# A change to a kernel

A Trainium2 kernel in Tile for eight cores. Each change is traced through the code before it is run; then its result is given, and at the end why.

## The inputs

From the reference program:

~~~python
kernel_name = 'mk_seq_postln_d1_jaxref_r8_65ff3b'
~~~

The reference program's inputs, by name, type and shape, before any split over the cores:

~~~text
L0_attn_hidden_states: bfloat16 [2, 1024, 128]
L0_attn_Wq: bfloat16 [128, 128]
L0_attn_bq: bfloat16 [128]
L0_attn_Wk: bfloat16 [128, 128]
L0_attn_bk: bfloat16 [128]
L0_attn_Wv: bfloat16 [128, 128]
L0_attn_bv: bfloat16 [128]
L0_ffn_ln1_g: bfloat16 [128]
L0_ffn_ln1_b: bfloat16 [128]
L0_ffn_ln2_g: bfloat16 [128]
L0_ffn_ln2_b: bfloat16 [128]
L0_ffn_wq: bfloat16 [128, 128]
L0_ffn_bq: bfloat16 [128]
L0_ffn_wk: bfloat16 [128, 128]
L0_ffn_bk: bfloat16 [128]
L0_ffn_wv: bfloat16 [128, 128]
L0_ffn_bv: bfloat16 [128]
L0_ffn_wo: bfloat16 [128, 128]
L0_ffn_bo: bfloat16 [128]
L0_ffn_gate_w: bfloat16 [128, 8]
L0_ffn_gate_b: bfloat16 [8]
L0_ffn_w1: bfloat16 [8, 128, 512]
L0_ffn_b1: bfloat16 [8, 512]
L0_ffn_w2: bfloat16 [8, 512, 128]
L0_ffn_b2: bfloat16 [8, 128]
~~~

## The kernel

This version passes the check below. Parts that the changes do not touch are left out, as marked.

~~~python
import contextlib
import math
import concourse.bass as bass
from concourse import mybir
BF = mybir.dt.bfloat16
F16 = mybir.dt.float16
F32 = mybir.dt.float32
I32 = mybir.dt.int32
U32 = mybir.dt.uint32
ACT = mybir.ActivationFunctionType
OP = mybir.AluOpType
AX = mybir.AxisListType
ENG = mybir.EngineType
EPS = 1e-5
# ... lines 15 to 22 stand in the diff
    return {"L0_attn_hidden_states": ("core_a", None, None)}
def redo_with_row_max(tc, ins, out, w, j4, b4):
    nc = tc.nc
    ident, colb, xg = w["ident"], w["colb"], w["xg"]
    with (
        tc.sbuf_pool(name="r_const", bufs=1) as cp,
        tc.sbuf_pool(name="r_work", bufs=2) as wp,
        tc.psum_pool(name="r_S", bufs=1) as psS,
        tc.psum_pool(name="r_T", bufs=1) as psT,
        tc.psum_pool(name="r_M", bufs=2) as psM,
    ):
        f32 = lambda shape, name: cp.tile(shape, F32, name="r_" + name)
        tmp = lambda shape, name: wp.tile(shape, F32, tag=name, name="r_" + name)
# ... lines 36 to 58 left out
        io = lambda t, pat, base: nc.gpsimd.iota(
            t, pattern=pat, base=base, channel_multiplier=0, allow_small_or_imprecise_dtypes=True
# ... lines 61 to 65 left out
        for t in (row, key):
            c = tmp([128, 8, 16], "edge")
            nc.vector.tensor_scalar(c[:], t[:], -1.0, 15.0, op0=OP.mult, op1=OP.add)
            nc.vector.tensor_tensor(out=t[:], in0=t[:], in1=c[:], op=OP.mult)
        nc.vector.tensor_tensor(out=dist[:], in0=dist[:], in1=dist[:], op=OP.mult)
        nc.vector.tensor_scalar(dist[:], dist[:], 1.5, None, op0=OP.is_gt)
        nc.vector.tensor_tensor(out=dist[:], in0=dist[:], in1=row[:], op=OP.mult)
        nc.vector.tensor_tensor(out=dist[:], in0=dist[:], in1=key[:], op=OP.mult)
        nc.vector.tensor_scalar(dist[:], dist[:], 0.5, -1e30, op0=OP.is_gt, op1=OP.mult)
# ... lines 75 to 77 left out
        pt = psT.tile([128, 2048], BF, tag="t", name="r_t")
        for c in range(8):
            nc.tensor.transpose(pt[:, c * 128 : c * 128 + 128], xg[:, c, :], ident[:])
        nc.vector.tensor_copy(
            XT[:].rearrange("k (p c) -> k c p", c=8), pt[:, 0:1024].rearrange("k (c p) -> k c p", p=128)
        )
        pt = psT.tile([128, 2048], BF, tag="t", name="r_t")
        for i in range(3):
            nc.tensor.transpose(pt[:, i * 128 : i * 128 + 128], w["wqkv"][:, i, :], ident[:])
        nc.vector.tensor_copy(WT[:].rearrange("k i f -> k (i f)"), pt[:, 0:384])
        def queries(t, wq, bias, src):
# ... lines 89 to 91 left out
            nc.vector.tensor_scalar(q[:], p[:, 0:128], bias, None, op0=OP.add)
            for h in range(16):
                nc.vector.tensor_scalar(Qm[:, t, h, :], q[:], hm[:, h : h + 1], None, op0=OP.mult)
        def attend(t, mask):
            o = tmp([128, 128], "o")
            for h in range(16):
# ... lines 98 to 102 left out
                if mask is None:
                    nc.vector.tensor_scalar(sm[:], s[:], SCALE, None, op0=OP.mult)
                else:
                    nc.vector.tensor_scalar(sm[:], s[:], SCALE, None, op0=OP.mult)
                    nc.vector.tensor_tensor(
                        out=sm[:].rearrange("p (b k) -> p b k", k=64), in0=sm[:].rearrange("p (b k) -> p b k", k=64),
                        in1=mask.unsqueeze(2).broadcast_to([128, 16, 64]), op=OP.add,
                    )
                mx = tmp([128, 1], "mx")
                nc.vector.tensor_reduce(out=mx[:], in_=sm[:], op=OP.max, axis=AX.X)
                nc.vector.tensor_scalar(mx[:], mx[:], -1.0, None, op0=OP.mult)
                p = tmp([128, 1024], "p")
                total = tmp([128, 1], "total")
                nc.scalar.activation(p[:], sm[:], ACT.Exp, bias=mx[:])
                nc.vector.tensor_reduce(out=total[:], in_=p[:], op=OP.add, axis=AX.X)
                ptr = psT.tile([128, 1024], F32, tag="t", name="r_tf")
# ... lines 119 to 130 left out
                nc.vector.tensor_scalar(o[:, h * 8 : h * 8 + 8], po[:, 0:8], rec[:], None, op0=OP.mult)
            return o
        def normalise(dst, y):
            st, mv, rs = tmp([128, 6], "st"), tmp([128, 2], "mv"), tmp([128, 1], "rs")
            nc.vector.bn_stats(st[:], y)
            nc.vector.bn_aggr(mv[:], st[:])
            nc.scalar.activation(rs[:], mv[:, 1:2], ACT.Ln, bias=eps[:])
            nc.scalar.activation(rs[:], rs[:], ACT.Exp, scale=-0.5)
            nc.vector.tensor_scalar(dst, y, mv[:, 0:1], rs[:], op0=OP.subtract, op1=OP.mult)
# ... lines 140 to 147 left out
        nc.vector.tensor_tensor(
            out=y[:], in0=res[:], in1=w["bvb"][:].unsqueeze(1).broadcast_to([128, 2, 128]), op=OP.add
        )
        x1 = f32([128, 2, 128], "x1")
        x2t = f32([128, 2, 128], "x2t")
        for t in range(2):
            queries(t, WT[:, 0, :], vcol(0), XT[:, bass.ds(j4 * 256 + t * 128, 128)])
        for i in range(2):
# ... lines 156 to 158 left out
            nc.vector.tensor_scalar(KT[:, sl], p[:], vcol(1), None, op0=OP.add)
# ... lines 160 to 165 left out
        for t in range(2):
            o = attend(t, mask[:, t, :])
            nc.vector.tensor_tensor(out=y[:, t, :], in0=y[:, t, :], in1=o[:], op=OP.add)
# ... lines 169 to 172 left out
            nc.vector.tensor_scalar(
                mine[:, t * 128 : t * 128 + 128], p[:, 0:128], vcol(2), vcol(3), op0=OP.mult, op1=OP.add
            )
        with tc.collective(
            replica_groups=[list(range(8))], shared_outs=[every[:], fin_all[:]], sems=2
        ) as cc:
# ... lines 179 to 184 left out
            for i in range(2):
# ... lines 186 to 188 left out
                nc.vector.tensor_scalar(KT[:, sl], p[:], vcol(5), None, op0=OP.add)
# ... lines 190 to 194 left out
            nc.vector.tensor_copy(bvc[:], vec[:, 8:9].broadcast_to([128, 128]))
# ... lines 196 to 198 left out
            nc.vector.tensor_tensor(out=bo2[:], in0=p[:, 0:128], in1=w["bob"][:], op=OP.add)
            vtf, B1C, b2f = f32([32, 128], "vtf"), f32([128, 32], "B1C"), f32([8, 128], "b2f")
            nc.vector.tensor_copy(vtf[:], w["vt"][:])
            nc.vector.tensor_copy(b2f[:], w["b2s"][:])
# ... lines 203 to 205 left out
            for t in range(2):
# ... lines 207 to 212 left out
                xt = x2t[:, t, :]
                nc.vector.tensor_tensor(out=xt, in0=p[:, 0:128], in1=bo2[:], op=OP.add)
                nc.vector.tensor_tensor(out=xt, in0=xt, in1=x1[:, t, :], op=OP.add)
# ... lines 216 to 219 left out
                nc.vector.tensor_scalar(h2[:], p[:, 0:128], vcol(6), vcol(7), op0=OP.mult, op1=OP.add)
                p = mm()
                nc.tensor.matmul(p[:, 0:8], h2[:], gwf[:], start=True, stop=True)
                lg, mx, oh = tmp([128, 8], "lg"), tmp([128, 8], "mx8"), tmp([128, 8], "oh")
                ix = wp.tile([128, 8], U32, tag="ix", name="r_ix")
                nc.vector.tensor_tensor(out=lg[:], in0=p[:, 0:8], in1=w["gb"][:], op=OP.add)
                nc.vector.max(mx[:], lg[:])
                nc.vector.max_index(ix[:], mx[:], lg[:])
                nc.vector.tensor_tensor(
                    out=oh[:], in0=w["iota"][:], in1=ix[:, 0:1].broadcast_to([128, 8]), op=OP.is_equal
                )
                p = transposed_rows = mm()
                nc.tensor.transpose(p[0:8, 0:128], oh[:], idf[:])
# ... lines 233 to 235 left out
                nc.tensor.matmul(p[:, 0:128], ohT[:], b2f[:], start=True, stop=True)
                acc = tmp([128, 128], "acc")
                nc.vector.tensor_tensor(out=acc[:], in0=p[:, 0:128], in1=xt, op=OP.add)
                nc.vector.tensor_tensor(out=acc[:], in0=acc[:], in1=x1[:, t, :], op=OP.add)
                for e in range(8):
# ... lines 241 to 252 left out
                    nc.vector.scalar_tensor_tensor(
                        out=acc[:], in0=p[:, 0:128], scalar=oh[:, e : e + 1], in1=acc[:], op0=OP.mult, op1=OP.add
                    )
                normalise(fin[:, t * 128 : t * 128 + 128], acc[:])
# ... lines 257 to 272 left out
def main_pass(tc, ins, out, cp):
# ... lines 274 to 277 left out
    AD = F16
    with (
        tc.sbuf_pool(name="work", bufs=2) as wp,
# ... lines 281 to 284 left out
    ):
# ... lines 286 to 298 left out
        nc.gpsimd.affine_select(
            out=ident[:], in_=ident[:], compare_op=OP.is_equal, fill=0.0, base=0,
            pattern=[[-1, 128]], channel_multiplier=1,
# ... lines 302 to 310 left out
        nc.gpsimd.affine_select(
            out=hm[:], in_=hm[:], compare_op=OP.is_ge, fill=0.0, base=0,
            pattern=[[-8, 16]], channel_multiplier=1,
        )
        nc.gpsimd.affine_select(
            out=hm[:], in_=hm[:], compare_op=OP.is_ge, fill=0.0, base=7,
            pattern=[[8, 16]], channel_multiplier=-1,
        )
        nc.gpsimd.dma_start(out=colb[:, 0:1], in_=A("bq")[:].unsqueeze(1))
        warm = cp.tile([128, 512], BF, name="warm")
        nc.vector.memset(warm[:], 0.0)
        pid = nc.partition_id()
        pw = psS.tile([128, 1024], F32, tag="S", name="pw")
        def keep_pe(k, tile=pw, n=512):
            for _ in range(k):
                nc.tensor.matmul(tile[:, 0:n], warm[:, 0:128], warm[:, 0:n], start=True, stop=True)
# ... lines 327 to 332 left out
        nc.sync.dma_start(out=bvb[:], in_=A("bv")[:].unsqueeze(0).broadcast_to([128, 128]))
        nc.sync.dma_start(out=xb[0:64, 1, :], in_=x2[bass.ds(j4 * 192 + 256, 64), :])
        for g, base in enumerate((0, 960, 64, 896)):
            nc.sync.dma_start(
                out=xb[64 + 16 * g : 80 + 16 * g, 1, :],
                in_=x2[base : base + 64, :].rearrange("(p c) f -> p c f", c=4)[:, bass.ds(j4, 1), :],
# ... lines 339 to 351 left out
        nc.sync.dma_start(out=bob[:], in_=Fn("bo")[:].unsqueeze(0).broadcast_to([128, 128]))
# ... lines 353 to 356 left out
        gb = cp.tile([128, 8], BF, name="gb")
        nc.sync.dma_start(out=gb[:], in_=Fn("gate_b")[:].unsqueeze(0).broadcast_to([128, 8]))
        b2s = cp.tile([8, 128], BF, name="b2s")
        nc.sync.dma_start(out=b2s[:], in_=Fn("b2")[:, :])
# ... lines 361 to 364 left out
        def load_experts():
            nc.vector.tensor_copy(w1s[:, 0, 0:1], mine[1][:, 0:1])
            nc.sync.dma_start(out=w1s[:], in_=Fn("w1").rearrange("e h f -> h e f"))
        def load_experts2():
            nc.vector.tensor_copy(w2s[:, 0, 0:1], every[0][:, 0, 0:1])
            nc.sync.dma_start(out=w2s[:], in_=Fn("w2").rearrange("e (c f) h -> f (e c) h", f=128))
# ... lines 371 to 378 left out
        nc.vector.tensor_reduce(out=hm4[:], in_=hm[:].rearrange("p (r a) -> p a r", a=4), op=OP.add, axis=AX.X)
        nc.vector.tensor_copy(HM4[:], hm4[:].unsqueeze(2).broadcast_to([128, 4, 128]))
        VEC = cp.tile([128, 9], F32, name="VEC")
        nc.gpsimd.tensor_copy(VEC[:, 0:1], colb[:, 0:1])
        nc.gpsimd.tensor_tensor(out=bqm[:], in0=hm4[:], in1=colb[:, 0:1].broadcast_to([128, 4]), op=OP.mult)
        HM = cp.tile([128, 16, 128], AD, name="HM")
        for h in (8, 12, 0, 4):
            nc.gpsimd.tensor_copy(HM[:, h : h + 4, :], hm[:, h : h + 4].unsqueeze(2).broadcast_to([128, 4, 128]))
# ... lines 387 to 390 left out
        iota = cp.tile([128, 8], U32, name="iota")
        nc.gpsimd.iota(iota[:], pattern=[[1, 8]], base=0, channel_multiplier=0)
# ... lines 393 to 410 left out
        pts = [
            psO.tile([128, 1024], BF, tag="O", name="pt0"),
            psO.tile([128, 1024], BF, tag="O", name="pt1"),
# ... lines 414 to 439 left out
        def mask_heads(dst, q, h0, h1):
            nc.vector.tensor_tensor(
                out=dst[:, h0:h1, :], in0=q.unsqueeze(1).broadcast_to([128, h1 - h0, 128]), in1=HM[:, h0:h1, :],
                op=OP.mult,
# ... lines 444 to 448 left out
        pqa = psO.tile([128, 512], F32, tag="O", name="pqa")
# ... lines 450 to 452 left out
        pkw = psO.tile([128, 512], F32, tag="O", name="pkw")
# ... lines 454 to 460 left out
        nc.vector.scalar_tensor_tensor(
            out=Qm4[:, 2:4, :], in0=pq[:, 0:128].unsqueeze(1).broadcast_to([128, 2, 128]), scalar=bq1,
            in1=HM4[:, 2:4, :], op0=OP.add, op1=OP.mult,
        )
        nc.scalar.copy(KW[:], pkw[:, 0:320])
        nc.vector.tensor_scalar(Qs[:, 0:192], pq[:, 0:192], bq1, None, op0=OP.add)
# ... lines 467 to 491 left out
        def qB():
# ... lines 493 to 498 left out
            nc.vector.tensor_scalar(Qs[:, 192:256], pq[:, 0:64], bq1, None, op0=OP.add)
# ... lines 500 to 509 left out
        def resid():
            nc.gpsimd.tensor_tensor(
                out=xbv[:], in0=xb[:], in1=bvb[:].unsqueeze(1).broadcast_to([128, 2, 128]), op=OP.add
# ... lines 513 to 516 left out
        def safe_count():
            cl = wp.tile([128, 4, 16], F32, tag="cl", name="cl")
            nc.vector.tensor_scalar(cl[:], chk[:], SUM_LO, SUM_HI, op0=OP.max, op1=OP.min)
            nc.vector.tensor_tensor(out=cl[:], in0=cl[:], in1=chk[:], op=OP.is_equal)
            with nc.allow_low_precision("a count up to 64"):
                nc.vector.tensor_reduce(out=fin[0][:, 128:129], in_=cl[:], op=OP.add, axis=AX.XY)
        def all_safe():
            pc = psM.tile([128, 512], F32, tag="m", name="pc")
            nc.tensor.matmul(pc[0:1, 0:8], ones[:], fin_all[0][:, :, 128], start=True, stop=True)
            tot = cp.tile([1, 1], F32, name="tot")
            nc.vector.tensor_reduce(out=tot[:], in_=pc[0:1, 0:8], op=OP.add, axis=AX.X)
            bad = cp.tile([1, 1], I32, name="bad")
            nc.vector.tensor_scalar(bad[:], tot[:], GOOD, None, op0=OP.not_equal)
            return nc.values_load(bad[:], min_val=0, max_val=1, skip_runtime_bounds_check_because="a comparison result")
        with tc.collective(
            replica_groups=[list(range(8))],
            shared_outs=[every[0][:], every[1][:], fin_all[0][:], fin_all[1][:]],
# ... lines 534 to 539 stand in the diff
                def S(self):
                    self.s = psS.tile([128, 1024], F32, tag="S", name="S")
                    self.pieces, calls = [], []
                    for k, unit in enumerate(self.pair):
                        off = 512 * k
                        for i, (vc, q0, nq, hs) in enumerate(unit):
                            n = len(hs) * nq
                            calls.append((i, k, vc, q0, nq, hs, off, n))
                            self.pieces.append((off, nq, vc, q0, hs))
                            off += n
                        self.width = off
                    for (i, k, vc, q0, nq, hs, off, n) in sorted(calls):
                        nc.tensor.matmul(
                            self.s[:, off : off + n], *self.KQ(vc, hs, q0, nq), start=True, stop=True,
                        )
                def E(self):
                    self.p = pp.tile([128, 1024], BF, tag="P", name="P")
                    w = self.width
                    nc.scalar.activation(self.p[:, 0:w], self.s[:, 0:w], ACT.Exp, bias=self.shift, scale=SCALE)
                def F(self):
# ... lines 560 to 565 stand in the diff
                            for r in range(4):
                                nc.tensor.matmul(
                                    O[:, 16 + 4 * r : 20 + 4 * r, :], self.p[:, off + r * 128 : off + r * 128 + 128],
                                    V1[:, vc, 4 * r : 4 * r + 4, :], start=False, stop=(vc == 6), skip_group_check=True,
                                )
                            continue
                        for a, h in enumerate(hs):
                            n = sset.get(h, 0) + nq
                            first = not sset
                            sset[h] = n
                            nc.tensor.matmul(
                                O[q0 : q0 + nq, h, :], self.p[:, off + a * nq : off + (a + 1) * nq], self.V(vc, h),
                                start=first, stop=(n == self.tot), skip_group_check=True,
                            )
            def s1_jobs(t):
                u = []
                hsr = [list(range(4 * r, 4 * r + 4)) for r in range(4)]
                if t == 0:
                    for c in (0, 8, 9):
# ... lines 585 to 595 stand in the diff
                if vc == 8:
                    nc.gpsimd.memset(v[0:64, :, 64:128], 0.0)
                elif vc == 9:
                    nc.gpsimd.memset(v[64:128, :, 0:64], 0.0)
                return vc >= 8
            def fixB(P, off, nq, vc, hs):
                if vc == 7:
                    v = P[:, off : off + 256].rearrange("p (h q) -> p h q", h=4)
                    nc.gpsimd.memset(v[:, :, 32:48], 0.0)
                return vc == 7
            nofix = lambda *a: False
            def rstd(var, name, scale=None, act=False):
                rs = wp.tile([128, 1], F32, tag="rs" + name, name="rs")
                if act:
                    nc.scalar.activation(rs[:], var, ACT.Ln, bias=epst[:])
                    nc.scalar.activation(rs[:], rs[:], ACT.Exp, scale=-0.5)
                    return rs
                ve = wp.tile([128, 1], F32, tag="ve" + name, name="ve")
                if scale is None:
                    nc.vector.tensor_scalar(ve[:], var, EPS, None, op0=OP.add)
                else:
                    nc.vector.tensor_scalar(ve[:], var, scale, EPS * EPS, op0=OP.mult, op1=OP.add)
                nc.gpsimd.tensor_tensor(out=rs[:], in0=ve[:], in1=mhalf[:], op=OP.pow)
                return rs
            def stats(y):
                st = wp.tile([128, 6], F32, tag="st", name="st")
                nc.vector.bn_stats(st[:], y)
                mv = wp.tile([128, 2], F32, tag="mv", name="mv")
                nc.vector.bn_aggr(mv[:], st[:])
                return mv[:, 0:1], mv[:, 1:2]
            def normed(O, k, dst):
                rec = wp.tile([128, 16], F32, tag="rec", name="rec")
                nc.vector.reciprocal(rec[:], O[:, 0:16, 8])
                nc.vector.tensor_tensor(
                    out=dst.rearrange("p (h d) -> p h d", d=8), in0=O[:, 0:16, 0:8],
                    in1=rec[:].unsqueeze(2).broadcast_to([128, 16, 8]), op=OP.mult,
                )
                nc.vector.tensor_copy(chk[:, k, :], O[:, 0:16, 8])
            og = cp.tile([128, 16, 9], F32, name="og")
            def take_diag():
                nc.vector.tensor_copy(og[:], OT["1", 1][:, 16:32, :])
            def add_diag():
                for a in range(4):
                    nc.tensor.matmul(
                        OT["1", 1][64:96, a:16:4, :], identf[:, 32 * a : 32 * a + 32],
                        og[:].rearrange("p (r a) d -> p r a d", a=4)[:, :, a, :], start=False, stop=False,
                        skip_group_check=True,
# ... lines 643 to 646 left out
            class Fin1:
                def __init__(self, t):
                    self.t = t
                def a(self, O):
                    t = self.t
                    self.y = y = wp.tile([128, 128], F32, tag="y", name="y")
                    normed(O, t, y[:])
                    nc.vector.tensor_tensor(out=y[:], in0=y[:], in1=xbv[:, t, :], op=OP.add)
                    self.m, self.v = stats(y[:])
                    rs = rstd(self.v, "a", 1.0 + EPS)
                    self.z = wp.tile([128, 128], AD, tag="z", name="z")
                    nc.vector.tensor_scalar(self.z[:], y[:], self.m, rs[:], op0=OP.subtract, op1=OP.mult)
                def b(self):
                    t = self.t
                    pz = psM.tile([128, 1024], AD, tag="m", name="pz")
                    nc.tensor.transpose(pz[:, 0:128], self.z[:], ident16[:])
                    nc.vector.tensor_scalar(mine[t][:], pz[:, 0:128], g1, b1l, op0=OP.mult, op1=OP.add)
                    inc = cc.remote_dma_broadcast_einops(
                        every[t][:], mine[t][:], remote_sem=cc.sems[t], repeat="R p f -> S p R f"
                    )
                    cc.wait_inc(cc.sems[t], inc, acquire=[every[t][:]])
                def c(self):
                    t = self.t
                    pq = psM.tile([128, 512], F32, tag="m", name="pq2")
                    nc.tensor.matmul(pq[:, 0:128], w2x[:, 0, :], mine[t][:], start=True, stop=True)
                    q2 = wp.tile([128, 128], AD, tag="q2", name="q2")
                    nc.vector.tensor_scalar(q2[:], pq[:, 0:128], bq2, None, op0=OP.add)
                    mask_heads(Q2m[:, t], q2[:], 0, 8)
                    mask_heads(Q2m[:, t], q2[:], 8, 16)
                def x1(self):
                    rs1 = rstd(self.v, "b")
                    nc.vector.tensor_scalar(
                        x1[:, self.t, :], self.y[:], self.m, rs1[:], op0=OP.subtract, op1=OP.mult
                    )
                def d(self):
                    t = self.t
                    pk = psM.tile([128, 512], F32, tag="m", name="pk3")
                    nc.tensor.matmul(pk[:], w2x[:, 1, :], every[t][:, bass.ds(b4, 4), :], start=True, stop=True)
                    nc.vector.tensor_copy(K2T[:, t, 0:128], pk[:, 0:128])
                    nc.vector.tensor_copy(K2T[:, t, 128:512], pk[:, 128:512])
# ... lines 687 to 690 left out
                        nc.tensor.matmul(
                            pv[:, s * 128 : s * 128 + 128], every[t][:, bass.ds(b4 + s, 1), :], w2x[:, 2, :],
                            start=True, stop=True,
                        )
                    nc.vector.tensor_copy(V2[:, 4 * t : 4 * t + 4, :, 0:8], r4(pv[:]))
            bo2 = cp.tile([128, 128], F32, name="bo2")
            bvc = cp.tile([128, 128], BF, name="bvc")
            B1C = cp.tile([128, 32], F32, name="B1C")
            NB1 = cp.tile([128, 32], F32, name="NB1")
            B1b = cp.tile([128, 32], BF, name="B1b")
            bw = cp.tile([128, 8], AD, name="bw")
            b2f = [cp.tile([128, 128], AD, name=f"b2f{t}") for t in range(2)]
            for t in range(2):
# ... lines 704 to 716 stand in the diff
                nc.tensor.matmul(pb[:, 0:128], bvc[:], w2x[:, 3, :], start=True, stop=True)
                nc.vector.tensor_tensor(out=bo2[:], in0=pb[:, 0:128], in1=bob[:], op=OP.add)
                pt = psM.tile([128, 1024], BF, tag="m", name="ptv")
                nc.tensor.transpose(pt[:, 0:32], vt[:], ident[0:32, 0:32])
                nc.vector.tensor_copy(B1C[:], pt[:, 0:32])
                nc.vector.tensor_scalar(NB1[:], B1C[:], -1.0, None, op0=OP.mult)
                nc.vector.tensor_copy(B1b[:], pt[:, 0:32])
            fold = {}
            def fold1(e):
                if e == 0:
                    fold["p"] = psM.tile([128, 512], F32, tag="m", name="pf")
                pf = fold["p"]
                for c in range(4):
                    i = e * 4 + c
                    nc.tensor.matmul(
                        pf[:, e : e + 1], w2s[:, i, :], B1b[:, i : i + 1], start=(c == 0), stop=(c == 3),
                    )
                if e == 7:
                    nc.vector.tensor_copy(bw[:], pf[:, 0:8])
# ... lines 736 to 749 stand in the diff
                    normed(O, 2 + t, self.on[:])
                def pre(self):
                    self.x1b = wp.tile([128, 128], F32, tag="x1b", name="x1b")
                    nc.gpsimd.tensor_tensor(out=self.x1b[:], in0=x1[:, self.t, :], in1=bo2[:], op=OP.add)
                def b(self):
                    pz = psM.tile([128, 1024], AD, tag="m", name="pzo")
                    nc.tensor.transpose(pz[:, 0:128], self.on[:], ident16[:])
                    self.onT = wp.tile([128, 128], AD, tag="onT", name="onT")
                    nc.vector.tensor_copy(self.onT[:], pz[:, 0:128])
                def c(self):
                    po = psM.tile([128, 512], F32, tag="m", name="po")
# ... lines 761 to 768 stand in the diff
                    nc.gpsimd.tensor_tensor(out=self.acc0[:], in0=self.x2t[:], in1=x1[:, self.t, :], op=OP.add)
                def d(self):
                    pz = psM.tile([128, 1024], AD, tag="m", name="pz2")
                    nc.tensor.transpose(pz[:, 0:128], self.z[:], ident16[:])
                    self.h2 = wp.tile([128, 128], AD, tag="h2", name="h2")
                    nc.vector.tensor_scalar(self.h2[:], pz[:, 0:128], g2, b2l, op0=OP.mult, op1=OP.add)
# ... lines 775 to 796 stand in the diff
                        nc.tensor.matmul(
# ... lines 798 to 805 stand in the diff
                    else:
                        nc.vector.tensor_tensor(
                            out=mid[:].rearrange("p (c q) -> p c q", c=4),
                            in0=pm[:].rearrange("p (c q) -> p c q", c=4),
# ... lines 810 to 815 stand in the diff
                    self.ohT = wp.tile([8, 128], AD, tag="ohT", name="ohT")
                    nc.vector.tensor_copy(self.ohT[:], pz[0:8, 0:128])
                def gate3(self):
                    pbb = psO.tile([128, 512], F32, tag="O", name="pbb")
                    nc.tensor.matmul(pbb[:, 0:128], self.ohT[:], b2f[self.t][0:8, :], start=True, stop=True)
# ... lines 821 to 847 stand in the diff
                        fin_all[t][:], fin[t][:], remote_sem=cc.sems[2 + t], repeat="R p f -> S p R f"
                    )
                    cc.wait_inc(cc.sems[2 + t], inc, acquire=[fin_all[t][:]])
            OT = {}
            def O1(t):
                def get():
                    if ("1", t) not in OT:
                        OT["1", t] = psO.tile([128, 16 + 16 * t, 9], F32, tag="O", name=f"O1{t}")
                    return OT["1", t]
                return get
            def O2(t):
                def get():
                    if ("2", t) not in OT:
                        OT["2", t] = psO.tile([128, 16, 9], F32, tag="O", name=f"O2{t}")
                    return OT["2", t]
                return get
            def kq(K, Q):
                return lambda vc, hs, q0, nq: (K(vc, slice(0, 128)), Q[:, hs[0] : hs[0] + len(hs), q0 : q0 + nq])
            def kq_rows(K, Q):
                def get(vc, hs, q0, nq):
                    rows = slice(hs[0] * 8, hs[0] * 8 + 32)
# ... lines 869 to 872 left out
                    return KC[rows, :]
                if vc >= 8:
                    lo = {8: 0, 9: 128, 10: 192}[vc]
                    return KW[rows, lo : lo + 128]
                return KT[rows, vc * 128 : vc * 128 + 128]
            V1f = lambda vc, h: V1[:, vc, h, :]
            K2f = lambda vc, rows: K2T[rows, vc // 4, (vc % 4) * 128 : (vc % 4) * 128 + 128]
            V2f = lambda vc, h: V2[:, vc, h, :]
            jobs = []
            for t in range(2):
                ss = {}
                tot = 384 if t == 0 else 128 + 128 + 112
# ... lines 885 to 890 stand in the diff
            n1 = len(jobs)
            s2 = []
            for t in range(2):
                ss = {}
                us = [[(vc, 0, 128, list(range(4 * r, 4 * r + 4)))] for vc in range(8) for r in range(4)]
                s2 += [
                    Job(us[i : i + 2], kq(K2f, Q2m[:, t]), O2(t), V2f, -SHIFT2, nofix, 1024, ss)
                    for i in range(0, 32, 2)
                ]
            jobs += s2[0:8] + s2[16 : 16 + COVER] + s2[8:16] + s2[16 + COVER :]
            n = len(jobs)
            nA2 = n1 + 16 + COVER
            f1 = [Fin1(t) for t in range(2)]
            tl = [Tail(0, False), Tail(1, True)]
            fill, pre = {}, {}
            before = lambda i, f: pre.setdefault(i, []).append(f)
            at = lambda i, f: fill.setdefault(i, []).append(f)
            at(0, qB)
            at(1, lambda: vB([1, 2, 3, 4]))
            at(2, lambda: vB([5, 6, 7, 10]))
            at(2, resid)
# ... lines 912 to 926 stand in the diff
            at(s + 3, f1[1].b)
            at(s + 4, f1[1].c)
            at(s + 6, f1[1].d)
            at(s + 7, f1[1].e)
            at(s + 3, load_experts)
            at(s + 8, f1[1].x1)
            at(s + 9, biases)
            at(s + 10, tl[0].pre)
            at(s + 10, tl[1].pre)
            for e in range(8):
                at(s + 10 + e // 2, lambda e=e: fold1(e))
            at(s + 15, fold2)
            s = nA2 - 1
            t0 = tl[0]
# ... lines 941 to 957 stand in the diff
            jobs[1].E()
            pwo = psO.tile([128, 512], F32, tag="O", name="pwo")
            keep_pe(2, pwo)
            vA()
            keep_pe(1, pwo)
            pend = []
            for i in range(n):
                if i + 2 < n:
                    jobs[i + 2].S()
                    jobs[i + 2].E()
                for f in pre.get(i, []):
                    f()
                for j in pend:
                    j.PV()
                pend = []
                if jobs[i].F():
                    pend.append(jobs[i])
                else:
                    jobs[i].PV()
                for f in fill.get(i, []):
                    f()
            spool.close()
            mids = lambda b: out[b, 128:896, :].rearrange("(j p) f -> p j f", p=192)
            with tc.psum_pool(name="psT", bufs=4) as psT:
                t1 = tl[1]
                def keep_warm(k):
# ... lines 984 to 1006 stand in the diff
                t1.fin2()
                flag = all_safe()
            for b in range(2):
# ... lines 1010 to 1016 stand in the diff
                )
        kept = dict(
            ident=ident, hm=hm, colb=colb, xg=xg, w2x=w2x, gw=gw, w1s=w1s, w2s=w2s, wqkv=wqkv, bvb=bvb, bob=bob,
            vt=vt, b2s=b2s, gb=gb, iota=iota, j4=j4, b4=b4,
        )
    return flag, kept
~~~

## The check

Each version is built for the chip and then run in the instruction-level simulator with its race detector on. The run must end, and the outputs must be finite and agree with the reference within bounds. A version can fail by a data race, a semaphore race, a deadlock, NaN or inf, wrong values, a read of memory that it has not written, or a refusal by the build. The simulator fills memory that was never written with NaN and refuses most reads of bytes that still belong to an earlier tile. Tile gives a tile its slot at its first write; tiles of one tag take their slots in the order in which the code first writes them, while other ready work may be reordered; a deadlock over slots is found when the kernel is built.

## Change 1, to the kernel above

~~~diff
--- before.py
+++ after.py
@@ -15,8 +15,8 @@
 SCALE = 1.0 / math.sqrt(8.0)
 SHIFT2 = 50.0
 FW = (130, 128)
-ROWS, COVER = 2, 1
-ACT_E = (0, 2, 3, 5, 7)
+ROWS, COVER = 2, 2
+ACT_E = ((4, 5, 6, 7), (0, 2, 3, 5, 7))
 SUM_LO, SUM_HI = 1e-26, 1e30
 GOOD = 8.0 * 128 * 64
 def input_shard_spec():
@@ -534,6 +534,7 @@
             sems=4,
         ) as cc:
             class Job:
+                clear = None
                 def __init__(self, pair, KQ, O, V, shift, fix, tot, sset):
                     self.pair, self.KQ, self.O, self.V = pair, KQ, O, V
                     self.shift, self.fix, self.tot, self.sset = shift, fix, tot, sset
@@ -560,6 +561,9 @@
                     return any([self.fix(self.p, off, nq, vc, hs) for (off, nq, vc, q0, hs) in self.pieces])
                 def PV(self):
                     O, sset = self.O(), self.sset
+                    if self.clear is not None:
+                        nc.tensor.matmul(O[:], warm[:, 0:128], warm[:, 0:288], start=True, stop=False, skip_group_check=True)
+                        sset["zero"] = 0
                     for (off, nq, vc, q0, hs) in self.pieces:
                         if len(hs) == 16:
                             assert sset
@@ -585,11 +589,11 @@
                         u += [[(c, 0, 128, hs)] for hs in hsr]
                     u = u[0:2] + u[4:12] + u[2:4]
                 else:
-                    u += [[(0, 0, 128, hs)] for hs in hsr]
-                    u += [[(c, 64, 32, list(range(16)))] for c in (2, 3, 4, 5, 6)]
+                    g = [[(c, 64, 32, list(range(16)))] for c in (2, 3, 4, 5, 6)]
                     near = [[(9, 0, 64, hs), (10, 0, 64, hs)] for hs in hsr]
                     w = [[(1, 64, 48, hs), (7, 64, 64, hs)] for hs in hsr]
-                    u += [w[0], near[0], w[1], near[1], w[2], near[2], w[3], near[3]]
+                    c0 = [[(0, 0, 128, hs)] for hs in hsr]
+                    u += c0[0:2] + g + [w[0], near[0], w[1], near[1], w[2], near[2], w[3], near[3]] + c0[2:4]
                 return [u[i : i + 2] for i in range(0, len(u), 2)]
             def fixA(P, off, nq, vc, hs):
                 v = P[:, off : off + 512].rearrange("p (h q) -> p h q", h=4)
@@ -704,13 +708,14 @@
                 nc.gpsimd.memset(b2f[t][:], 0.0)
             esel = cp.tile([128, 8, 128], AD, name="esel")
             nc.gpsimd.tensor_copy(esel[:], ident16[:, 0:8].unsqueeze(2).broadcast_to([128, 8, 128]))
-            dvsel = cp.tile([8, 1], F32, name="dvsel")
-            nc.gpsimd.memset(dvsel[:], 1.0)
-            for e in ACT_E:
-                nc.gpsimd.affine_select(
-                    out=dvsel[:], in_=dvsel[:], compare_op=OP.not_equal, fill=0.0, base=-e,
-                    pattern=[[0, 1]], channel_multiplier=1,
-                )
+            dvsel = [cp.tile([8, 1], F32, name=f"dvsel{t}") for t in range(2)]
+            for t in range(2):
+                nc.gpsimd.memset(dvsel[t][:], 1.0)
+                for e in ACT_E[t]:
+                    nc.gpsimd.affine_select(
+                        out=dvsel[t][:], in_=dvsel[t][:], compare_op=OP.not_equal, fill=0.0, base=-e,
+                        pattern=[[0, 1]], channel_multiplier=1,
+                    )
             def biases():
                 pb = psM.tile([128, 512], F32, tag="m", name="pb")
                 nc.gpsimd.tensor_copy(bvc[:], VEC[:, 8:9].broadcast_to([128, 128]))
@@ -736,14 +741,15 @@
             def fold2():
                 pt = psM.tile([128, 1024], AD, tag="m", name="ptf")
                 nc.tensor.transpose(pt[0:8, 0:128], bw[:], ident16[:])
-                nc.vector.tensor_tensor(out=b2f[0][0:8, :], in0=pt[0:8, 0:128], in1=b2s[:], op=OP.add)
-                nc.vector.scalar_tensor_tensor(
-                    out=b2f[1][0:8, :], in0=pt[0:8, 0:128], scalar=dvsel[:], in1=b2s[:], op0=OP.mult, op1=OP.add
-                )
+                for t in range(2):
+                    nc.vector.scalar_tensor_tensor(
+                        out=b2f[t][0:8, :], in0=pt[0:8, 0:128], scalar=dvsel[t][:], in1=b2s[:], op0=OP.mult, op1=OP.add
+                    )
+            late = [None]
             class Tail:
                 def __init__(self, t, exposed):
                     self.t, self.exposed = t, exposed
-                    self.mids, self.pms = {}, {}
+                    self.mids, self.pms, self.pys = {}, {}, {}
                 def a(self, O):
                     t = self.t
                     self.on = wp.tile([128, 128], AD, tag="on", name="on")
@@ -761,8 +767,10 @@
                     nc.tensor.matmul(po[:, 0:128], self.onT[:], w2x[:, 3, :], start=True, stop=True)
                     self.x2t = wp.tile([128, 128], F32, tag="x2t", name="x2t")
                     nc.vector.tensor_tensor(out=self.x2t[:], in0=po[:, 0:128], in1=self.x1b[:], op=OP.add)
-                    m, v = stats(self.x2t[:])
-                    rs = rstd(v, "c", act=self.exposed)
+                    self.m, v = stats(self.x2t[:])
+                    self.rs = rstd(v, "c", act=self.exposed)
+                def c2(self):
+                    m, rs = self.m, self.rs
                     self.z = wp.tile([128, 128], AD, tag="z2", name="z2")
                     nc.vector.tensor_scalar(self.z[:], self.x2t[:], m, rs[:], op0=OP.subtract, op1=OP.mult)
                     self.acc0 = wp.tile([128, 128], F32, tag="acc0", name="acc0")
@@ -775,22 +783,25 @@
                 def gate(self):
                     pg = psM.tile([128, 512], F32, tag="m", name="pg")
                     nc.tensor.matmul(pg[:, 0:8], self.h2[:], gw[:], start=True, stop=True)
-                    lgt = wp.tile([128, 8], F32, tag="lgt", name="lgt")
-                    nc.vector.tensor_tensor(out=lgt[:], in0=pg[:, 0:8], in1=gb[:], op=OP.add)
-                    mx = wp.tile([128, 8], F32, tag="mx", name="mx")
-                    nc.vector.max(mx[:], lgt[:])
-                    ix = wp.tile([128, 8], U32, tag="ix", name="ix")
-                    nc.vector.max_index(ix[:], mx[:], lgt[:])
+                    self.lgt = wp.tile([128, 8], F32, tag="lgt", name="lgt")
+                    nc.vector.tensor_tensor(out=self.lgt[:], in0=pg[:, 0:8], in1=gb[:], op=OP.add)
+                def ga(self):
+                    self.mx = wp.tile([128, 8], F32, tag="mx", name="mx")
+                    nc.vector.max(self.mx[:], self.lgt[:])
+                def gb(self):
+                    self.ix = wp.tile([128, 8], U32, tag="ix", name="ix")
+                    nc.vector.max_index(self.ix[:], self.mx[:], self.lgt[:])
+                def gc(self):
                     self.oh = wp.tile([128, 8], F32, tag="oh", name="oh")
                     nc.vector.tensor_tensor(
-                        out=self.oh[:], in0=iota[:], in1=ix[:, 0:1].broadcast_to([128, 8]), op=OP.is_equal
+                        out=self.oh[:], in0=iota[:], in1=self.ix[:, 0:1].broadcast_to([128, 8]), op=OP.is_equal
                     )
                     if not self.exposed:
                         self.ohb = wp.tile([128, 8], AD, tag="ohb", name="ohb")
                         nc.vector.tensor_copy(self.ohb[:], self.oh[:])
                 def w1(self, e):
-                    if self.exposed:
-                        pm = psT.tile([128, 512], F32, tag="t", name="pmt")
+                    if late[0]:
+                        pm = late[0].tile([128, 512], F32, tag="t", name="pmt")
                     else:
                         pm = psM.tile([128, 512], F32, tag="m", name="pm")
                     for f in range(4):
@@ -798,8 +809,11 @@
                             pm[:, f * 128 : f * 128 + 128], w1s[:, e, f * 128 : f * 128 + 128], self.h2[:],
                             start=True, stop=True,
                         )
+                    self.pms[e] = pm
+                def relu(self, e):
+                    pm = self.pms[e]
                     mid = wp.tile([128, 512], AD, tag="mid", name="mid", bufs=4)
-                    if self.exposed and e in ACT_E:
+                    if e in ACT_E[self.t]:
                         for f in range(4):
                             sl = slice(f * 128, f * 128 + 128)
                             nc.scalar.activation(mid[:, sl], pm[:, sl], ACT.Relu, bias=B1C[:, e * 4 + f : e * 4 + f + 1])
@@ -810,6 +824,9 @@
                             in1=NB1[:, e * 4 : e * 4 + 4].unsqueeze(2).broadcast_to([128, 4, 128]), op=OP.max,
                         )
                     self.mids[e] = mid
+                def wr(self, e):
+                    self.w1(e)
+                    self.relu(e)
                 def gate2(self):
                     pz = psM.tile([128, 1024], AD, tag="m", name="pz3")
                     nc.tensor.transpose(pz[0:8, 0:128], self.ohb[:], ident16[:])
@@ -821,27 +838,33 @@
                     nc.vector.tensor_tensor(out=self.acc0[:], in0=pbb[:, 0:128], in1=self.acc0[:], op=OP.add)
                 def w2(self, e):
                     mid = self.mids[e]
-                    if self.exposed:
+                    if late[0]:
                         py = psM.tile([128, 512], F32, tag="m", name="py")
-                        nc.tensor.matmul(py[:, 0:128], esel[:, e, :], b2f[self.t][:], start=True, stop=False)
                     else:
                         py = psO.tile([128, 512], F32, tag="O", name="py")
+                    if self.exposed:
+                        nc.tensor.matmul(py[:, 0:128], esel[:, e, :], b2f[self.t][:], start=True, stop=False)
                     for f in range(4):
                         nc.tensor.matmul(
                             py[:, 0:128], mid[:, f * 128 : f * 128 + 128], w2s[:, e * 4 + f, :],
                             start=(not self.exposed and f == 0), stop=(f == 3),
                         )
-                    eng = nc.vector
-                    eng.scalar_tensor_tensor(
-                        out=self.acc0[:], in0=py[:, 0:128], scalar=self.oh[:, e : e + 1], in1=self.acc0[:],
+                    self.pys[e] = py
+                def acc(self, e):
+                    nc.vector.scalar_tensor_tensor(
+                        out=self.acc0[:], in0=self.pys[e][:, 0:128], scalar=self.oh[:, e : e + 1], in1=self.acc0[:],
                         op0=OP.mult, op1=OP.add,
                     )
+                def wa(self, e):
+                    self.w2(e)
+                    self.acc(e)
                 def fin1(self):
                     self.m, v = stats(self.acc0[:])
                     self.rs = rstd(v, "f", act=self.exposed)
                 def fin2(self):
                     t = self.t
-                    nc.vector.tensor_scalar(
+                    eng = nc.vector if self.exposed else nc.gpsimd
+                    eng.tensor_scalar(
                         fin[t][:, 0:128], self.acc0[:], self.m, self.rs[:], op0=OP.subtract, op1=OP.mult
                     )
                     inc = cc.remote_dma_broadcast_einops(
@@ -885,6 +908,8 @@
                 jobs += [
                     Job(p, kq(K1f, Qm[:, t]), O1(t), V1f, 0.0, fixA if t == 0 else fixB, tot, ss) for p in s1_jobs(t)
                 ]
+                if t == 1:
+                    jobs[-9].clear = ss
             for j in jobs[0:ROWS]:
                 j.KQ = kq_rows(K1f, Qm4)
             nA1 = 6
@@ -912,15 +937,15 @@
             at(3, lambda: kfull(0))
             at(4, lambda: kfull(1))
             at(nA1, vecs)
-            at(nA1 + 5, take_diag)
-            before(nA1 + 8, add_diag)
+            at(nA1 + 4, take_diag)
+            before(nA1 + 6, add_diag)
             s = nA1 - 1
             at(s, lambda: f1[0].a(OT["1", 0]))
             at(s + 3, f1[0].b)
             at(s + 4, f1[0].c)
             at(s + 9, f1[0].x1)
             before(s + 7, f1[0].d)
-            at(s + 7, f1[0].e)
+            at(s + 8, f1[0].e)
             at(s + 7, load_experts2)
             s = n1 - 1
             at(s, lambda: f1[1].a(OT["1", 1]))
@@ -941,17 +966,16 @@
             at(s, lambda: t0.a(OT["2", 0]))
             at(s + 1, t0.b)
             at(s + 2, t0.c)
+            at(s + 2, t0.c2)
             at(s + 5, t0.d)
-            at(s + 6, t0.gate)
-            at(s + 6, lambda: t0.w1(0))
+            for f in (t0.gate, t0.ga, t0.gb, t0.gc, lambda: t0.wr(0)):
+                at(s + 6, f)
             at(s + 7, t0.gate2)
-            at(s + 7, lambda: t0.w1(1))
+            at(s + 7, lambda: t0.wa(0))
             at(s + 8, t0.gate3)
-            at(s + 8, lambda: t0.w2(0))
-            for e in range(2, 8):
-                at(s + 7 + e, lambda e=e: t0.w1(e))
-                at(s + 7 + e, lambda e=e: t0.w2(e - 1))
-            at(s + 15, lambda: t0.w2(7))
+            for e in range(1, 4):
+                at(s + 6 + 2 * e, lambda e=e: t0.wr(e))
+                at(s + 7 + 2 * e, lambda e=e: t0.wa(e))
             jobs[0].S()
             jobs[0].E()
             jobs[1].S()
@@ -984,23 +1008,49 @@
                     for _ in range(k):
                         pw = psT.tile([128, 512], F32, tag="t", name="pw")
                         nc.tensor.matmul(pw[:], warm[:, 0:128], warm[:], start=True, stop=True)
+                late[0] = psT
                 t1.a(OT["2", 1])
+                t0.wr(4)
+                t1.b()
+                t0.wr(5)
+                t1.c()
+                t0.w2(4)
+                t0.acc(4)
+                keep_warm(1)
+                t0.w1(6)
                 safe_count()
+                t1.c2()
+                t0.relu(6)
+                t0.w1(7)
+                t0.w2(5)
+                t1.d()
+                t0.acc(5)
+                t1.gate()
+                t1.w1(0)
+                t1.ga()
+                t1.w1(1)
+                t0.w2(6)
+                t1.gb()
+                t0.acc(6)
+                t1.gc()
+                t1.relu(0)
+                t1.relu(1)
+                t0.relu(7)
+                t1.wr(2)
+                t1.wr(3)
+                t1.wa(0)
+                t1.wr(4)
+                t1.wa(1)
+                t1.wr(5)
+                t0.wa(7)
+                t1.wa(2)
                 t0.fin1()
-                t1.b()
-                keep_warm(2)
-                t1.c()
+                t1.wr(6)
+                t1.wa(3)
                 t0.fin2()
-                keep_warm(6)
-                t1.d()
-                keep_warm(1)
-                t1.gate()
-                for e in range(4):
-                    t1.w1(e)
-                for e in range(8):
-                    t1.w2(e)
-                    if e + 4 < 8:
-                        t1.w1(e + 4)
+                t1.wr(7)
+                for e in range(4, 8):
+                    t1.wa(e)
                 for b in range(2):
                     nc.sync.dma_start(out=mids(b)[0:128], in_=fin_all[0][:, 4 * b : 4 * b + 4, 0:128])
                 t1.fin1()
@@ -1010,7 +1060,7 @@
                 eng = (nc.sync, nc.scalar)[b]
                 eng.dma_start(out=mids(b)[128:192], in_=fin_all[1][0:64, 4 * b : 4 * b + 4, :])
             for g, base in enumerate((0, 960, 64, 896)):
-                eng = (nc.sync, nc.gpsimd, nc.scalar, nc.gpsimd)[g]
+                eng = (nc.sync, nc.gpsimd, nc.gpsimd, nc.gpsimd)[g]
                 eng.dma_start(
                     out=out[:, base : base + 64, :].rearrange("b (p j) f -> p b (j f)", j=4),
                     in_=fin_all[1][64 + 16 * g : 80 + 16 * g, :, :].rearrange("p (b j) f -> p b (j f)", b=2),
~~~

### Trace

1. Hunks in order.
 - `COVER` 1→2; `ACT_E` becomes one tuple per tail.
 - `Job.clear`, and in `PV` a zero matmul over all of `O` (tag "O").
 - `s1_jobs(1)`: unit order changes.
 - `dvsel` becomes two [8,1] tiles; `fold2` scales both `b2f`.
 - `Tail`: `c` split into `c`/`c2`, `gate` into `gate`/`ga`/`gb`/`gc`, `w1` into `w1`/`relu`, `w2` into `w2`/`acc`; `late[0]` picks tag "t" of `psT` and "m" in place of "m" and "O".
 - `fin2` of tail 0 moves to `nc.gpsimd`.
 - `jobs[-9].clear = ss`; `take_diag`, `add_diag` and `f1[0].e` move.
 - Tail 0 keeps experts 0 to 3 in the loop; 4 to 7 go into the final block, mixed with tail 1.
 - One output DMA moves from `nc.scalar` to `nc.gpsimd`.

2. Job list for t=1. Units: 2 of `c0`, 5 of `g`, 8 of `w`/`near`, 2 of `c0`: 17, so 9 jobs. t=0 has 12 units, 6 jobs, indices 0-5. t=1 therefore has 6:(c0,c0), 7:(g2,g3), 8:(g4,g5), 9:(g6,w0), 10:(near0,w1), 11:(near1,w2), 12:(near2,w3), 13:(near3,c0), 14:(c0). `jobs[-9]` is index 6, the first job to write O1(1). `ss` is an empty dict there, but the test is `is not None`, so the clear runs.

3. Does any Exp read a hole in the S tile? A `w` unit is 4*48+4*64=448 columns, shorter than 512. It always stands at k=1 (jobs 9 to 12), and `width` ends at 960 there. Every k=0 unit is 512 wide. No unwritten column is read.

4. Zero matmul: `O[:]` is [128,32,9], 288 fp32 = 1152 bytes, inside one 2 KiB bank; `warm[:, 0:288]` is bf16 zeros from the memset. The output is 3-D and the moving operand 2-D, both of 288 elements; `pk[:]` against `every[t][:, bass.ds(b4, 4), :]` already mixes ranks. `start=True` clears and then sets bits over 128 partitions. The Trainium skill's PSUM page says a later matmul without `first_mm` adds where the bit is set, so all later pieces add onto zero. `sset["zero"] = 0` makes `first` False for every later piece, so no second clear happens. The key cannot meet an integer head. The `assert sset` of the 16-head branch holds.

5. Stop counts: heads 0-3 get 128 (job 6), 112 (w0), 128 (near0): 368 = `tot`. Heads 12-15 get w3 in job 12, near3 in 13 and c0 in 14, the same 368. Counts agree.

6. Are K, V and Q ready for the earlier `g`? Job 7's S is emitted at i=5; `kfull(0)`, `kfull(1)` are in fills 3 and 4, `vB` in 1 and 2, `qB` in 0. The bodies are partly left out, but all come before i=5 in code order, and the old job 7 already needed heads 8-15 there.

7. Does `take_diag` read complete columns 16:32? `g6` is in job 9, whose `w0` has vc 7, so `F` returns True and PV is delayed to i=10. Pending PVs run before `fill[10]`, and `take_diag` is at nA1+4=10. The copy follows the `vc == 6` matmul. `add_diag` is in `pre[12]`, after the copy. `f1[1].a` sits in `fill[14]`; job 14 has no vc 7 and its PV runs at 14. Job 12's delayed PV ran at 13. The accumulator is complete when read.

8. Later schedule: n1=15, n=47, nA2=33. `f1[0].d` is in `pre[12]`, `f1[0].e` now in fill 13; job 15's S is at i=13 and its PV at 15. The COVER jobs 23 and 24 use Q2m[1] (fill 18) and vc 0 keys. Jobs 25 on use t=1 keys from fills 20 and 21, with S at 23. Tail 0 with s=32: the last entry is `wa(3)` at 45, below 47, so none is dropped.

9. "O" slots in the tail loop: O2(1) holds one from job 23. `t0.a` reads O2(0) at 32. `py` of expert 0 at 39, `pbb` at 40 and the next `py` each end at an `acc` or add emitted directly after. Even one remaining slot serves them. `acc(0)` before `gate3` only swaps additions.

10. Names: the new method `gb` could be suspected of hiding the bias tile in `gate`. A class body is not an enclosing scope for its methods, so `in1=gb[:]` still finds the `cp` tile, and `kept` also gets the tile. `self.m` and `self.rs` set in `c` are read in `c2` before `fin1` overwrites them.

11. Bias arithmetic: the VectorE route gives max(x,-b1), needing the folded term; the ScalarE route gives relu(x+b1). `dvsel[t]` is 0 for exactly `ACT_E[t]`, and `relu` tests `e in ACT_E[self.t]`. Tail 0 adds `b2f[0]` by `gate3`, tail 1 by the `esel` matmul. Flags: tail 0 starts at f==0, tail 1 with the bias matmul, whatever `late[0]` is. Values agree.

12. "mid" has 4 slots. After `t0.w2(6)` the order is t1.0, t1.1, t0.7, t1.2, t1.3: five, while `t1.wa(0)` follows `t1.wr(3)`. Deadlock over the slot? The fifth first write is expert 3's relu on ScalarE. It waits for `t1.w2(0)` on TensorE, which needs mid t1.0 (written earlier) and a `py`; ahead of it on TensorE is `w1(3)`, which needs only a "t" slot. Nothing there depends on relu 3. Next, relu 4 on VectorE waits for `w2(1)`; its `py` needs nothing later than `acc(0)`, which precedes relu 4. relu 5 on ScalarE waits for `t0.w2(7)`, whose `py` can take the one `acc(0)` released. relu 6 and 7 take slots freed by `wa(2)` and `wa(3)`. No cycle.

13. "t" has 4 slots: t0.4, t0.5, pw, t0.6, t0.7, t1.0, t1.1, t1.2. The fifth takes one read by relu 4; t1.2 needs relu 6, emitted before. "m" (count left out): at most `py5` and `pz2` overlap, then `pg` follows `acc(5)`; the old tail also kept a `py` beside other uses. Tags "h2", "oh", "acc0" have two slots for two tails.

14. `fin2` on GpSimd: `acc0`, `m`, `rs` and `fin` are SBUF tiles, so the ban on PSUM for GpSimd is not touched. `safe_count` writes column 128 of `fin[0]` earlier in code than the broadcast, and after `t1.a` filled `chk`. The wait keeps `acquire=[fin_all[t][:]]` before the output DMAs. The DMA moved to `nc.gpsimd` has the shape its siblings already have there.

15. No fault was found. The riskiest access is the out-of-order accumulation in O1(1), closed by the zero matmul with `sset["zero"] = 0`; next is the fifth "mid", closed by `t1.w2(0)` not depending on relu 3. The forecast is a pass; what remains open is in the left-out pool sizes.

Verdict before the run: it passes the check (chance of passing: 83 in 100).

### Result

The version passed the check.

## Why change 1 passed

A near version read memory that it had not written, or went out of bounds:

~~~text
concourse.bass_interp.WorkerFailure: Worker process crashed during simulation: 1 (exit code 1), 3 (exit code 1), 4 (exit code 1), 5 (exit code 1), 6 (exit code 1), 7 (exit code 1)
Worker 1 raised RuntimeError: Attempt to read data for psum tensor O11_458 (id: 29) accessed memory that's potentially conflicting with
- pwo_314 (line 977, id: 14)
(The other workers' errors are in this exception's `raised`, and on stderr.)
~~~

From that version to this one:

~~~diff
--- before.py
+++ after.py
@@ -535,4 +535,5 @@
         ) as cc:
             class Job:
+                clear = None
                 def __init__(self, pair, KQ, O, V, shift, fix, tot, sset):
                     self.pair, self.KQ, self.O, self.V = pair, KQ, O, V
@@ -561,4 +562,7 @@
                 def PV(self):
                     O, sset = self.O(), self.sset
+                    if self.clear is not None:
+                        nc.tensor.matmul(O[:], warm[:, 0:128], warm[:, 0:288], start=True, stop=False, skip_group_check=True)
+                        sset["zero"] = 0
                     for (off, nq, vc, q0, hs) in self.pieces:
                         if len(hs) == 16:
@@ -905,4 +909,6 @@
                     Job(p, kq(K1f, Qm[:, t]), O1(t), V1f, 0.0, fixA if t == 0 else fixB, tot, ss) for p in s1_jobs(t)
                 ]
+                if t == 1:
+                    jobs[-9].clear = ss
             for j in jobs[0:ROWS]:
                 j.KQ = kq_rows(K1f, Qm4)
~~~

The easiest thing to break was the accumulator behind `O1(1)`. The new order `c0[0:2] + g + [...] + c0[2:4]` leaves heads 8 to 15 without a full 128-row write until jobs 13 and 14. Before that, `add_diag` writes rows 64 to 95 of all heads, and `w` writes `(1, 64, 48, hs)`, rows 64 to 111, then `(7, 64, 64, hs)`, rows 64 to 127.

The Trainium skill's PSUM page says a matmul sets the bit for its columns over every 32-partition quadrant it touches. The 48-row piece therefore marks rows 112 to 127 unwritten but set, and the 64-row piece adds onto whatever lies there.

In the near version the message says a read of `O11_458` met bytes of `pwo_314`, an earlier tile that fits the same "O" slot. It names no instruction. The `w` pair of heads 8 to 11 is the likely reader; `add_diag` meets those heads earlier, but with bits cleared by the first `start=True`.

The passing version runs `nc.tensor.matmul(O[:], warm[:, 0:128], warm[:, 0:288], start=True, ...)` first. All 128 rows of all 288 columns become zero with bits set, and `sset["zero"] = 0` prevents a second clear. In the older order all four `c0` units came first and wrote all 128 rows of heads 0 to 15.

On a chip. No chip run of this version is shown, and a pass in the simulator leaves that open.

The trace in hindsight. The forecast was right. Step 4 decided it: all later pieces add onto zero. It did not say why that is needed, namely rows 112 to 127 of heads 8 to 15.

Step 13 is false in "the old tail also kept a py beside other uses": in the old tail each printed "m" tile was read inside the method that wrote it, so no other "m" tile was live with `py` in code order. The overlap of `py` for expert 5 with `pz2` is new.

Step 8 is too wide in "Jobs 25 on use t=1 keys": jobs 25 to 32 and 39 to 46 do, but jobs 33 to 38 take vc 1 to 3, which are t=0 keys. Those are written earlier, so nothing turns on it.

Steps 6, 9 and 13 rested on left-out bodies and pool sizes. The pass settles that the "O" and "m" slots suffice and that the tensor shapes of the zero matmul are accepted.

To carry over. When accumulation pieces over one PSUM tile are reordered, check that every row of each touched quadrant was written before a partial-quadrant piece sets the bits and a wider piece adds; a zeroing matmul over the whole tile closes this.
